# A change to a kernel

A Trainium2 kernel in raw Bass. Each change is traced through the code before it is run; then its result is given, and at the end why.

## The inputs

From the reference program:

~~~python
kernel_name = 'mk_vit_tower_postln_d2_tok_img1024_r4_68bce4'
~~~

The reference program's inputs, by name, type and shape:

~~~text
x: float32 [16, 3, 96, 96]
L0_tok_W: float32 [768, 256]
L0_tok_b: float32 [256]
L0_attn_Wq: float32 [256, 256]
L0_attn_Wk: float32 [256, 256]
L0_attn_Wv: float32 [256, 256]
L0_attn_Wo: float32 [256, 256]
L0_attn_bo: float32 [256]
L0_attn_rel_emb: float32 [32, 16]
L0_ffn_gate_w: bfloat16 [32, 256]
L0_ffn_bias: float32 [32]
L0_ffn_W1: bfloat16 [32, 256, 128]
L0_ffn_W3: bfloat16 [32, 256, 128]
L0_ffn_W2: bfloat16 [32, 128, 256]
L0_ffn_sw1: bfloat16 [128, 256]
L0_ffn_sw3: bfloat16 [128, 256]
L0_ffn_sw2: bfloat16 [256, 128]
L1_attn_w_qkv: float32 [768, 256]
L1_attn_w_out: float32 [256, 256]
L1_attn_b_out: float32 [256]
L1_ffn_phi_w: float32 [2048, 256]
L1_ffn_phi_b: float32 [2048]
L1_ffn_expert_w: float32 [64, 256, 256]
L1_ffn_expert_b: float32 [64, 256]
~~~

## The kernel

This version passes the check below. Parts that the changes do not touch are left out, as marked.

~~~python
from contextlib import ExitStack
import concourse.bass as bass
from concourse import mybir
ALU = mybir.AluOpType
ACT = mybir.ActivationFunctionType
AX = mybir.AxisListType
F32 = mybir.dt.float32
F16 = mybir.dt.float16
BF16 = mybir.dt.bfloat16
U32 = mybir.dt.uint32
P = 128
NIMG, SEQ = 16, 36
TOK = NIMG * SEQ
D = 256
KD = D // P
TILES = -(-TOK // P)
TPAD = TILES * P
LAST = TOK - (TILES - 1) * P
HEADS, DH = 16, 16
HH = HEADS // KD
GROUP = NIMG // 2
GT = GROUP * SEQ
SLOT = 64
PAIRS = NIMG // 2
PATCH_K = 768 // P
NEXP, TOPK, CAP = 32, 4, 256
CHUNKS = [(0, 256), (256, TOK - 256)]
SE, SP = 64, 32
NP_ = SE * SP
NPT = NP_ // P
HALF = NP_ // 2
EPS = 1e-5
SCALE = DH ** -0.5
MOE_W = 2 * KD * P + D
MOE_CHUNK = 3
PARTS = 4
MOE_LAG = 4
PHI_AT = (3, 6, 9, 12)
BIAS_AT = 10
UNITS = 2 * (NEXP + 1)
EW_SLOTS = 32
C_SCALE = 1024.0
W_SCALE = 256.0
SPLIT = ((0, 0), (0, 1), (1, 0))
EW_DMA = 2
BUCKETS = 32
CF = {}
CB = {}
# ... lines 49 to 53 left out
CF_W = _at
# ... lines 55 to 58 left out
CB_W = _at + _at % 2
class Chain:
    def __init__(self, eng, sem):
        self.eng, self.sem, self.n = eng, sem, 0
    def mark(self, ins):
        ins.then_inc(self.sem, 1)
        self.n += 1
        return self.n
    def need(self, n):
        self.eng.wait_ge(self.sem, n)
    def link(self, ins):
        self.need(self.mark(ins))
def build(nc, a, out):
    ctx = ExitStack()
    with ctx:
        def sb(name, shape, dt=F32):
            return ctx.enter_context(nc.sbuf_tensor("sb_" + name, shape, dt))
        def sem(name):
            return ctx.enter_context(nc.semaphore(name))
        bank = [ctx.enter_context(nc.psum_tensor(f"bank{i}", [P, 512], F32)) for i in range(8)]
# ... lines 79 to 95 left out
        stats = sb("stats", [P, 8, 6])
# ... lines 97 to 105 left out
        def carve(at, *shape):
            n = 1
            for s in shape:
                n *= s
            v = r1[:, at:at + n]
            assert at + n <= R1, (at, shape)
            if len(shape) > 1:
                names = "abcdef"[:len(shape)]
                v = v.rearrange("p (" + " ".join(names) + ") -> p " + " ".join(names),
                                **{x: s for x, s in zip(names[1:], shape[1:])})
            return v
        patches = carve(0, PATCH_K, TOK)
        tokw = carve(PATCH_K * TOK, PATCH_K, D)
        BD = carve(0, 4, GROUP, HH, SEQ)
        at = 4 * GROUP * HH * SEQ
# ... lines 121 to 129 left out
        PT = carve(at, 2, HEADS // 2, 2, SEQ); at += 2 * HEADS * SEQ
        sm0 = carve(at, 3, 3, HEADS); at += 9 * HEADS
        at = low
# ... lines 133 to 136 left out
        at = 0
# ... lines 138 to 152 left out
        at = 0
        L = carve(at, TILES, NP_); at += TILES * NP_
        Eb = carve(at, 3, HALF)
        Dp = carve(at + 3 * HALF, 3 * HALF).bitcast(F16).rearrange("p (b j n) -> p b j n", b=3, j=2)
        CT = carve(at, 2 * NPT * P).bitcast(F16).rearrange("p (b j n t) -> p b j n t", b=2, j=2, n=NPT)
        at += 2 * NPT * P
        ebr = [None, carve(at, NPT // 2, D)]; at += NPT // 2 * D
# ... lines 160 to 162 left out
        ebr[0] = carve(at, NPT // 2, D); at += NPT // 2 * D
        smD = carve(at, 2, 2, HALF // SP); at += 4 * HALF // SP
        smC = carve(at, TILES, 3, SP); at += 3 * TILES * SP
        Xs = Yt
        AW_SLOTS, PHI_SLOTS, BIAS_SLOTS = 6, NP_ // D, NP_ // (KD * D)
        LOW = EW_SLOTS - PHI_SLOTS - BIAS_SLOTS - BIAS_SLOTS // 2
        HALF_BIAS = EW_SLOTS - PHI_SLOTS - BIAS_SLOTS // 2
        def slot_floats(e0, e1):
            return ew[:, e0:e1].rearrange("p a b c -> p (a b c)")
# ... lines 172 to 176 left out
        FIRST = LOW + PHI_SLOTS + AW_SLOTS
        AGAIN = FIRST + EW_SLOTS - LOW
        def expert_at(e, n=1):
            if e < LOW:
                return ew[:, e:e + n]
            if e < LOW + PHI_SLOTS:
                return phi_slots[:, e - LOW:e - LOW + n]
            if e < FIRST:
                return aw[:, e - LOW - PHI_SLOTS:e - LOW - PHI_SLOTS + n]
            if e < AGAIN:
                return ew[:, e - FIRST + LOW:e - FIRST + LOW + n]
            return ew[:, e - AGAIN:e - AGAIN + n]
        gT_dram = nc.dram_tensor("gT_scratch", [NEXP, TOK], F32, kind="Internal").ap()
        S = {}
        def s(name):
            if name not in S:
                S[name] = sem(name)
            return S[name]
# ... lines 195 to 201 left out
        ld_eb = [sem(f"ld_eb{i}") for i in range(2)]
# ... lines 203 to 213 left out
        def tiles(t):
            return P if t < TILES - 1 else LAST
        def rows(b, t):
            return bank[b + t // 2][:, (t % 2) * D:(t % 2 + 1) * D]
        def piece(g, dh):
            return dh * 2 + g
        @block.sync
        def _(sp):
# ... lines 222 to 253 left out
            def load_experts(e0, e1):
                for e in range(e0, e1, EW_DMA):
                    i = e // EW_DMA
                    if i >= len(ld_ew):
                        sp.wait_ge(ld_ew[i % len(ld_ew)], 16)
                    sp.dma_start(expert_at(e, EW_DMA).rearrange("p n k h -> p (n k) h"),
                                 ewd[:, e:e + EW_DMA].rearrange("p n k h -> p (n k) h")).then_inc(ld_ew[i % len(ld_ew)], 16)
            def slot_bias(hf):
                for j in range(4):
                    sp.dma_start(ebr[hf][32 * j:32 * j + 32].rearrange("p n d -> p (n d)"),
                                 a["expert_b"][j, hf * NPT // 2 * D:(hf + 1) * NPT // 2 * D]
                                 .partition_broadcast(32)).then_inc(ld_eb[hf], 16)
            sp.dma_start(phib[0:96, :], a["phi_b"].partition_broadcast(96)).then_inc(s("ld_phib"), 16)
            load_experts(0, LOW)
# ... lines 268 to 276 left out
            for n in range(2, NPT):
                e = AGAIN + 4 * (n - 2)
                if e < SE:
                    sp.wait_ge(s("yt_mm"), n - 1)
                    load_experts(e, min(e + 4, SE))
            outs = 0
# ... lines 283 to 289 left out
        def _(pe):
            mm = nc.tensor.matmul
            def proj(b, w, g, dh, src=hT):
                for k in range(KD):
                    m = mm(bank[b][:, 0:GT], aw[:, w, k, dh * P:(dh + 1) * P], src[:, k, g * GT:(g + 1) * GT],
                           start=(k == 0), stop=(k == KD - 1))
                return m
            def values(w, b, signal, first=0):
                for j in range(2):
                    for k in range(KD):
                        m = mm(bank[first + b][:, j * D:(j + 1) * D],
                               xTi[:, k, 4 * b + 2 * j:4 * b + 2 * j + 2, :].rearrange("p i t -> p (i t)"),
                               aw[:, w, k, :], start=(k == 0), stop=(k == KD - 1), skip_group_check=True)
                m.then_inc(s(signal), 1)
            def out_proj(w, signal):
                for t in range(TILES):
                    for k in range(KD):
                        m = mm(rows(0, t), oT[:, k, t * P:(t + 1) * P], aw[:, w, k, :],
                               start=(k == 0), stop=(k == KD - 1), skip_group_check=True)
                    m.then_inc(s(signal), 1)
            def turn(base):
                for t in range(TILES):
                    pe.wait_ge(s("ln_ok"), base + t + 1)
                    for dh in range(KD):
                        to = bank[3 + dh][:, t * P:(t + 1) * P] if t < 4 else bank[5 + dh][:, 0:P]
                        m = nc.tensor.transpose(to, h[:, t, dh * P:(dh + 1) * P], ident)
                m.then_inc(s("lnT_mm"), 1)
# ... lines 317 to 371 left out
            def turn0(i):
                pe.wait_ge(s("p_ok"), i + 1)
                if i == 0:
                    pe.wait_ge(s("v_sb_a"), 4)
                    pe.wait_ge(s("v_sb_d"), 4)
                if i >= 1:
                    pe.wait_ge(s("pt_ok"), i)
                for hp in range(HEADS // 2):
                    m = nc.tensor.transpose(bank[4 + hp // 4][:, (hp % 4) * P:(hp % 4 + 1) * P],
                                            Pb[:, i % 2, hp].rearrange("p a b -> p (a b)"), ident)
                m.then_inc(s("tr_mm"), 1)
            def apply0(i):
                pe.wait_ge(s("pt_ok"), i + 1)
                if i >= 2:
                    pe.wait_ge(s("oT_ok"), i - 1)
                for im in range(2):
                    for hp in range(HEADS // 2):
                        m = mm(bank[6 + i % 2][32 * (hp % 4):32 * (hp % 4) + 32,
                                              (hp // 4) * 2 * SEQ + im * SEQ:(hp // 4) * 2 * SEQ + (im + 1) * SEQ],
                               Vbd[:, 2 * i + im, hp, :], PT[:, i % 2, hp, im, :],
                               start=True, stop=True, skip_group_check=True)
                m.then_inc(s("av_mm"), 1)
# ... lines 394 to 421 left out
            def queue_places():
                pe.wait_ge(s("mask_ok"), 1)
                for t in range(TILES):
                    for j in range(t + 1):
                        m = mm(bank[7][:, t * NEXP:(t + 1) * NEXP], cbv["before" if j == t else "ones"],
                               maskb[:, j, :], start=(j == 0), stop=(j == t), skip_group_check=True)
                m.then_inc(s("pos_mm"), 1)
            def turn_gates():
                pe.wait_ge(s("g_ok"), 1)
                for t in range(TILES):
                    b, o = (7, t * P) if t < 4 else (0, 0)
                    m = nc.tensor.transpose(bank[b][0:NEXP, o:o + P], rsc[:, 5, t, :], ident)
                m.then_inc(s("gT_mm"), 1)
            def up(u):
                e, ch = u // 2, u % 2
                t0, n = CHUNKS[ch]
                pe.wait_ge(ld_moe[e // MOE_CHUNK], 16)
                if u >= 2:
# ... lines 440 to 449 left out
            def down(u):
                e, ch = u // 2, u % 2
                t0, n = CHUNKS[ch]
                pe.wait_ge(s("parts_ok"), u + 1)
                if u == 0:
# ... lines 455 to 528 left out
            pe.wait_ge(s("phib_ok"), 1)
            def logits(u):
                hf, t = u // TILES, u % TILES
                for q in range(2):
                    n = 2 * u + q
                    if n >= 4:
                        pe.wait_ge(s("l_sb"), n - 3)
                    o = hf * HALF + q * 512
                    mm(bank[n % 4][:, :], cbv["ones"][0:96], phib3[0:96, o:o + 512], start=True, stop=False)
                    for k in range(KD):
                        for i, j in SPLIT:
                            m = mm(bank[n % 4][:, :], (xhi, xlo)[i][:, k, t * P:(t + 1) * P],
                                   phip[:, j, k, o:o + 512], start=False, stop=(k == KD - 1 and i == 1))
                    m.then_inc(s("l_mm"), 1)
            def gather(u):
                hf, t = u // TILES, u % TILES
                pe.wait_ge(s("dl_ok"), u + 1)
                if u == 0:
                    pe.wait_ge(s("hl_ok"), 1)
                if u == TILES:
                    pe.wait_ge(s("xt_sb"), 4)
                k = tiles(t)
                for n in range(8):
                    for i, j in SPLIT:
                        m = mm(bank[4 + n // 2][:, (n % 2) * D:(n % 2 + 1) * D],
                               Dp[0:k, u % 3, i, n * P:(n + 1) * P], hp[0:k, t, j, :],
                               start=(t == 0 and n % 2 == 0 and i + j == 0), stop=(t == TILES - 1 and i == 1),
                               skip_group_check=True)
                m.then_inc(s("xt_mm"), 1)
            def slots_in(n):
                pe.wait_ge(s("xtan"), n + 1)
                if n >= 2:
                    pe.wait_ge(s("xtT_sb"), n - 1)
                for k in range(KD):
                    m = nc.tensor.transpose(bank[n % 2][:, k * P:(k + 1) * P], Xs[:, n, k * P:(k + 1) * P], ident)
                m.then_inc(s("xtT_mm"), 1)
            def slots_out(n):
                pe.wait_ge(s("xtT_sb"), n + 1)
                if n >= 2:
                    pe.wait_ge(s("yt_sb"), n - 1)
                for e in range(4 * n, 4 * n + 4, EW_DMA):
                    i = e // EW_DMA
                    pe.wait_ge(ld_ew[i % len(ld_ew)], 16 * (i // len(ld_ew) + 1))
                for k in range(KD):
                    for j in range(4):
                        e = 4 * n + j
                        m = mm(bank[2 + n % 2][32 * j:32 * j + 32, 0:D], XTt[:, n % 2, k, 32 * j:32 * j + 32],
                               expert_at(e)[:, 0, k, :], start=(k == 0), stop=(k == KD - 1), skip_group_check=True)
                m.then_inc(s("yt_mm"), 1)
            def turn_weights(t):
                if t == 0:
                    pe.wait_ge(s("xt_sb"), 8)
                pe.wait_ge(s("nC"), t + 1)
                for b in range(4):
                    if t >= 1:
                        pe.wait_ge(s("ct_lo"), 4 * (t - 1) + b + 1)
                    for q in range(4):
                        n = 4 * b + q
                        m = nc.tensor.transpose(bank[4 + b][:, q * P:(q + 1) * P], L[:, t, n * P:(n + 1) * P], ident)
                    m.then_inc(s("ct_mm"), 1)
            def combine(t):
                pe.wait_ge(s("ct_sb"), 4 * (t + 1))
                pe.wait_ge(s("ct_lo"), 4 * (t + 1))
                if t == 0:
                    pe.wait_ge(s("yh_ok"), NPT)
                    pe.wait_ge(s("yl_ok"), NPT)
                    pe.wait_ge(s("yt_sb"), NPT)
                    pe.wait_ge(s("xtT_sb"), NPT)
                if t >= 2:
                    pe.wait_ge(s("y_sb"), t - 1)
                k = tiles(t)
                for n in range(NPT):
                    for i, j in SPLIT:
                        m = mm(bank[t % 2][0:k, 0:D], CT[:, t % 2, i, n, 0:k], Yp[:, n, j, :],
                               start=(n == 0 and i + j == 0), stop=(n == NPT - 1 and i == 1))
                m.then_inc(s("y_mm"), 1)
            def slots(n0, n1):
                for n in range(n0, n1 + 1):
                    if n < n1:
                        slots_in(n)
                    if n > n0:
                        slots_out(n - 1)
            for u in range(2 * TILES + 3):
                if u < 2 * TILES:
                    logits(u)
                if u >= 3:
                    gather(u - 3)
            pe.wait_ge(s("l_sb"), 4 * TILES)
            slots(0, NPT // 2)
            turn_weights(0)
            slots(NPT // 2, NPT)
            for t in range(1, TILES + 1):
                if t < TILES:
                    turn_weights(t)
                combine(t - 1)
        @block.scalar
        def _(act):
            A = nc.scalar.activation
            def scaled_copies(to, src):
                for hd in range(HH):
                    m = A(to[:, :, hd, :], src, ACT.Copy, scale=c["head"][:, hd:hd + 1])
                return m
            def values_evac(b, im, signal, first=0):
                v = bank[first + b][64 * im:64 * im + 64, :].rearrange("p (j h a d) -> p j h a d", j=2, a=2, d=DH)
                for par in range(2):
                    to = Vbd[64 * par:64 * par + 64, 4 * b:4 * b + 4].rearrange("p (j i) h d -> p j i h d", i=2)
                    m = A(to[:, :, im, :, DH * par:DH * par + DH], v[:, :, :, par, :], ACT.Copy)
                m.then_inc(s(signal), 1)
            def std(n, width):
                act.wait_ge(s("var_ok"), n)
                A(ln[:, 1, 0:width], ln[:, 0, 0:width], ACT.Sqrt).then_inc(s("std_ok"), 1)
# ... lines 640 to 659 left out
            def evac_pt(i):
                act.wait_ge(s("tr_mm"), i + 1)
                if i >= 2:
                    act.wait_ge(s("av_mm"), i - 1)
                for b in range(2):
                    m = A(PT[:, i % 2, 4 * b:4 * b + 4],
                          bank[4 + b][:, :].rearrange("p (h i q) -> p h i q", h=4, i=2)[:, :, :, 0:SEQ], ACT.Copy)
                m.then_inc(s("pt_ok"), 1)
# ... lines 668 to 681 left out
            def unit(u):
                return u % 2, CHUNKS[u % 2][1]
            def silu(u):
                act.wait_ge(s("ab_mm"), u + 1)
                if u >= 2:
                    act.wait_ge(s("p1_ok"), u - 1)
                A(act_s[:, u % 2, 0:unit(u)[1]], bank[3 + 2 * (u % 2)][:, 0:unit(u)[1]], ACT.Silu)\
                    .then_inc(s("silu_ok"), 1)
            def high(u):
                act.wait_ge(s("m_ok"), u + 1)
                if u >= PARTS:
                    act.wait_ge(s("w2_used"), u - PARTS + 1)
                n = unit(u)[1]
                A(parts[:, u % PARTS, 0, 0:n], act_m[:, u % 3, 0:n], ACT.Copy).then_inc(s("hi_ok"), 1)
            def middle(u):
                act.wait_ge(s("rest_ok"), u + 1)
                n = unit(u)[1]
                A(parts[:, u % PARTS, 1, 0:n], act_r[:, u % 2, 0:n], ACT.Copy).then_inc(s("mid_ok"), 1)
# ... lines 700 to 714 left out
            def plain1(u):
                src = Qs[:, 1, u, :].rearrange("p (i t) -> p i t", i=GROUP)
                scaled_copies(BD[:, 2 * u + 1], src).then_inc(s("q1a_ok"), 1)
# ... lines 718 to 753 left out
            A(hp[:, :, 0, :], h[:, :, :], ACT.Copy).then_inc(s("hh_ok"), 1)
            def exp_c(t):
                act.wait_ge(s("sC"), t + 1)
                A(L[:, t, :], L[:, t, :], ACT.Exp).then_inc(s("eC"), 1)
            def slots_tanh(n):
                if n % 8 == 0:
                    act.wait_ge(s("xln"), n // 8 + 1)
                i = n % 8
                A(Xs[:, n, :], Xs[:, n, :], ACT.Tanh, bias=ln[:, 4, i:i + 1], scale=ln[:, 2, i:i + 1])\
                    .then_inc(s("xtan"), 1)
            def slots_turned(n):
                act.wait_ge(s("xtT_mm"), n + 1)
                if n >= 2:
                    act.wait_ge(s("yt_mm"), n - 1)
                A(XTt[:, n % 2].rearrange("p a b -> p (a b)"), bank[n % 2][:, 0:D], ACT.Copy).then_inc(s("xtT_sb"), 1)
            def slots_high(n):
                act.wait_ge(s("yt_sb"), n + 1)
                A(Yp[:, n, 0, :], ebr[n // (NPT // 2)][:, n % (NPT // 2), :], ACT.Copy).then_inc(s("yh_ok"), 1)
            def slots(hf):
                n0 = hf * NPT // 2
                for n in range(n0 - 2, n0 + NPT // 2 + 2):
                    if n0 <= n < n0 + NPT // 2:
                        slots_turned(n)
                    if n + 2 < n0 + NPT // 2:
                        slots_tanh(n + 2)
                    if n - 2 >= n0:
                        slots_high(n - 2)
            def slots_std(hf):
                act.wait_ge(s("xvar"), hf + 1)
                A(ln[:, 1, 0:8], ln[:, 0, 0:8], ACT.Sqrt).then_inc(s("xstd"), 1)
            def weights_turned(t):
                for b in range(4):
                    act.wait_ge(s("ct_mm"), 4 * t + b + 1)
                    if t >= 2 and b == 0:
                        act.wait_ge(s("y_mm"), t - 1)
                    A(CT[:, t % 2, 0, 4 * b:4 * b + 4].rearrange("p a b -> p (a b)"), bank[4 + b][:, :],
                      ACT.Copy, scale=C_SCALE).then_inc(s("ct_sb"), 1)
            def logits_out(u):
                hf, t = u // TILES, u % TILES
                for q in range(2):
                    o = hf * HALF + q * 512
                    act.wait_ge(s("l_mm"), 2 * u + q + 1)
                    A(L[:, t, o:o + 512], bank[(2 * u + q) % 4][:, :], ACT.Copy, scale=1.0 / W_SCALE)\
                        .then_inc(s("l_sb"), 1)
            def exp_d(u):
                act.wait_ge(s("sD"), u + 1)
                A(Eb[:, u % 3, :], Eb[:, u % 3, :], ACT.Exp).then_inc(s("eD"), 1)
            def high_d(u):
                act.wait_ge(s("nD"), u + 1)
                if u >= 3:
                    act.wait_ge(s("xt_mm"), u - 2)
                A(Dp[:, u % 3, 0, :], Eb[:, u % 3, :], ACT.Copy, scale=C_SCALE).then_inc(s("dh_ok"), 1)
            for u in range(2 * TILES + 2):
                if u < 2 * TILES:
                    logits_out(u)
                if 1 <= u <= 2 * TILES:
                    exp_d(u - 1)
                if u >= 2:
                    high_d(u - 2)
            slots_std(0)
            slots(0)
            exp_c(0)
            exp_c(1)
            weights_turned(0)
            slots_std(1)
            slots(1)
            for t in range(1, TILES):
                if t + 1 < TILES:
                    exp_c(t + 1)
                weights_turned(t)
            std(4, TILES)
        @block.vector
        def _(dve):
            V = nc.vector
            ch = Chain(dve, s("dve_chain"))
            link = ch.link
            def layernorm(n0, signal, counts, k_last):
                added = []
                for b in range(3):
                    dve.wait_ge(s(signal), counts[b])
                    w, k = (2, P) if b < 2 else (1, k_last)
                    added.append(ch.mark(V.tensor_tensor(
                        h[0:k, 2 * b:2 * b + w, :], bank[b][0:k, 0:w * D].rearrange("p (t d) -> p t d", t=w),
                        h[0:k, 2 * b:2 * b + w, :], ALU.add)))
                    if b:
                        statistics(2 * b - 2, 2, added[b - 1])
                statistics(TILES - 1, 1, added[2])
                for t in range(TILES):
                    m = V.bn_aggr(mv[:, t, :], stats[:, t, :])
                link(m)
                rstd(n0, TILES, "var_ok", "std_ok")
                for t in range(TILES):
                    V.tensor_scalar(h[:, t, :], h[:, t, :], mv[:, t, 0:1], ln[:, 2, t:t + 1], ALU.subtract,
                                    ALU.mult).then_inc(s("ln_ok"), 1)
            def turned(n):
                dve.wait_ge(s("lnT_mm"), n)
                V.tensor_copy(hT[:, 1, 0:4 * P], bank[4][:, :])
                V.tensor_copy(hT[:, 1, 4 * P:TPAD], bank[6][:, 0:P]).then_inc(s("lnT_sb"), 1)
            def low_rows(n):
                dve.wait_ge(s("lnT_mm"), n)
                for dh in range(KD):
                    dve.wait_ge(s("xhi_ok"), (n - 1) + dh + 1)
                    V.tensor_tensor(xlo[:, dh, 0:4 * P], bank[3 + dh][:, :], xhi[:, dh, 0:4 * P], ALU.subtract)
                    V.tensor_tensor(xlo[:, dh, 4 * P:TPAD], bank[5 + dh][:, 0:P], xhi[:, dh, 4 * P:TPAD],
                                    ALU.subtract).then_inc(s("lnT_sb"), 1)
            def statistics(t0, n, after):
                ch.need(after)
                for t in range(t0, t0 + n):
                    m = V.bn_stats(stats[:, t, :], h[:, t, :])
                ch.link(m)
            def rstd(n, w, sv, ss):
                V.tensor_scalar(ln[:, 0, 0:w], mv[:, 0:w, 1], EPS, None, ALU.add).then_inc(s(sv), 1)
                newton(n, w, ss, sv, n)
            def newton(n, w, ss, sv, nv):
                dve.wait_ge(s(sv), nv)
                dve.wait_ge(s(ss), n)
                link(V.reciprocal(ln[:, 2, 0:w], ln[:, 1, 0:w]))
                link(V.tensor_tensor(ln[:, 3, 0:w], ln[:, 2, 0:w], ln[:, 2, 0:w], ALU.mult))
                link(V.tensor_tensor(ln[:, 3, 0:w], ln[:, 3, 0:w], ln[:, 0, 0:w], ALU.mult))
                link(V.tensor_scalar(ln[:, 3, 0:w], ln[:, 3, 0:w], -0.5, 1.5, ALU.mult, ALU.add))
                link(V.tensor_tensor(ln[:, 2, 0:w], ln[:, 2, 0:w], ln[:, 3, 0:w], ALU.mult))
            def values_evac(b, im, signal, first=0):
                v = bank[first + b][64 * im:64 * im + 64, :].rearrange("p (j h a d) -> p j h a d", j=2, a=2, d=DH)
                for par in range(2):
                    to = Vbd[64 * par:64 * par + 64, 4 * b:4 * b + 4].rearrange("p (j i) h d -> p j i h d", i=2)
                    m = V.tensor_copy(to[:, :, im, :, DH * par:DH * par + DH], v[:, :, :, par, :])
                m.then_inc(s(signal), 1)
            def expand(to, src):
                return V.tensor_tensor(to, src.unsqueeze(2).broadcast_to([P, GROUP, HH, SEQ]),
                                       c["head"].unsqueeze(1).unsqueeze(3).broadcast_to([P, GROUP, HH, SEQ]),
                                       ALU.mult)
# ... lines 885 to 894 left out
            for hf in range(2):
                k0 = hf * (SEQ // 2)
                m = V.tensor_tensor(
                    bias0[:, :, k0:k0 + SEQ // 2],
                    bank[6 + hf][:, 0:SEQ // 2 * HEADS].rearrange("p (k h) -> p h k", h=HEADS),
                    c["cmask"][:, k0:k0 + SEQ // 2].unsqueeze(1).broadcast_to([P, HEADS, SEQ // 2]), ALU.add)
            m.then_inc(s("bias_ok"), 1)
            for i in range(3):
                dve.wait_ge(s("h_tr"), i + 1)
                w = 2 if i < 2 else 1
                V.tensor_tensor(h[:, 2 * i:2 * i + w, :],
                                bank[4 + i % 2][:, 0:w * D].rearrange("p (t d) -> p t d", t=w),
                                attn_b[:, :].unsqueeze(1).broadcast_to([P, w, D]), ALU.add).then_inc(s("h_res"), 1)
            dve.wait_ge(s("hT_mm"), 4)
            for g in range(2):
# ... lines 910 to 912 left out
            def add0(i):
                dve.wait_ge(s("sc_mm"), i + 1)
                if i >= 3:
                    dve.wait_ge(s("p_ok"), i - 2)
                for dh in range(KD):
                    m = V.tensor_tensor(S0[:, i % 3, 8 * dh:8 * dh + 8, :],
                                        bank[2 * (i % 2) + dh][:, 0:288].rearrange("p (h k) -> p h k", h=8),
                                        bias0[:, 8 * dh:8 * dh + 8, :], ALU.add)
                m.then_inc(s("sc_free"), 1)
                dve.wait_ge(s("sc_free"), i + 1)
                V.tensor_reduce(sm0[:, i % 3, 0, :], S0[:, i % 3], AX.X, ALU.max).then_inc(s("mx_ok"), 1)
            def sum0(i):
                dve.wait_ge(s("exp_ok"), i + 1)
                link(V.tensor_reduce(sm0[:, i % 3, 1, :], S0[:, i % 3], AX.X, ALU.add))
                V.reciprocal(sm0[:, i % 3, 2, :], sm0[:, i % 3, 1, :]).then_inc(s("rs_ok"), 1)
            def out0(i):
                dve.wait_ge(s("av_mm"), i + 1)
                V.tensor_copy(oT[:, :, 2 * i * SEQ:2 * (i + 1) * SEQ],
                              bank[6 + i % 2][:, 0:4 * SEQ].rearrange("p (a b) -> p a b", a=KD)).then_inc(s("oT_ok"), 1)
# ... lines 932 to 946 left out
            link(V.tensor_tensor(rsc[:, 2], rsc[:, 1], route_b[:, :].unsqueeze(1).broadcast_to([P, TILES, NEXP]),
                                 ALU.add))
            for t in range(TILES):
                m = V.max(rmax[:, t, :], rsc[:, 2, t, :])
# ... lines 951 to 954 left out
            link(V.tensor_tensor(req, c["iota"].unsqueeze(1).unsqueeze(3).broadcast_to([P, TILES, NEXP, TOPK]),
                                 ridx[:, :, 0:TOPK].bitcast(U32).unsqueeze(2).broadcast_to([P, TILES, NEXP, TOPK]),
                                 ALU.is_equal))
            link(V.tensor_reduce(rsc[:, 3], req, AX.X, ALU.add))
            V.tensor_copy(maskb, rsc[:, 3]).then_inc(s("mask_ok"), 1)
            link(V.tensor_tensor(rsc[:, 4], rsc[:, 1], rsc[:, 3], ALU.mult))
            link(V.tensor_reduce(rsum[:, 0, :], rsc[:, 4], AX.X, ALU.add))
            link(V.tensor_scalar(rsum[:, 0, :], rsum[:, 0, :], 1e-12, None, ALU.max))
            link(V.reciprocal(rsum[:, 1, :], rsum[:, 0, :]))
            link(V.tensor_tensor(rsc[:, 4], rsc[:, 4], rsum[:, 1, :].unsqueeze(2).broadcast_to([P, TILES, NEXP]),
                                 ALU.mult))
# ... lines 966 to 969 left out
            def product(u):
                n = CHUNKS[u % 2][1]
                dve.wait_ge(s("silu_ok"), u + 1)
                if u >= 2:
                    dve.wait_ge(s("m_ok"), u - 1)
                V.tensor_tensor(act_p[:, u % 2, 0:n], bank[4 + 2 * (u % 2)][:, 0:n], act_s[:, u % 2, 0:n],
                                ALU.mult).then_inc(s("p1_ok"), 1)
            def rest(u):
                n = CHUNKS[u % 2][1]
                dve.wait_ge(s("hi_ok"), u + 1)
                V.tensor_tensor(act_r[:, u % 2, 0:n], act_m[:, u % 3, 0:n], parts[:, u % PARTS, 0, 0:n],
                                ALU.subtract).then_inc(s("rest_ok"), 1)
            def low_part(u):
                n = CHUNKS[u % 2][1]
                dve.wait_ge(s("mid_ok"), u + 1)
                V.tensor_tensor(parts[:, u % PARTS, 2, 0:n], act_r[:, u % 2, 0:n], parts[:, u % PARTS, 1, 0:n],
                                ALU.subtract).then_inc(s("parts_ok"), 1)
# ... lines 987 to 996 left out
            def by_image(v):
                return v.rearrange("p (i t) -> p i t", i=GROUP)
            for n in range(8):
                g, dh = n % 2, (n // 2) % 2
# ... lines 1001 to 1010 left out
                link(V.tensor_tensor(swapped, swapped, c["sin"].unsqueeze(1).broadcast_to([P, GROUP, SEQ]), ALU.mult))
                V.tensor_tensor(to, turned_x, swapped, ALU.add).then_inc(s("rope_ok"), 1)
            dve.wait_ge(s("zero_ok"), 6)
            for j in range(4):
                dve.wait_ge(s("v1_mm"), j + 1)
                values_evac(j, 1, "v1_d")
            def plain1(u):
                dve.wait_ge(s("s1_mm"), 4 * (u - 1))
                expand(BD[:, 2 * (u % 2) + 1], Qs[:, 1, u, :].rearrange("p (i t) -> p i t", i=GROUP))\
                    .then_inc(s("q1d_ok"), 1)
            def out1(st):
                u, j = st // 4, st % 4
                g, dh = u // 2, u % 2
                dve.wait_ge(s("av1_mm"), st + 1)
                link(V.reciprocal(dn1[:, st % 2, :], bank[5 + 2 * (st % 2)][:, 0:2 * SEQ]))
                o = (g * GROUP + 2 * j) * SEQ
                V.tensor_tensor(oT[:, dh, o:o + 2 * SEQ], bank[4 + 2 * (st % 2)][:, 0:2 * SEQ], dn1[:, st % 2, :],
                                ALU.mult).then_inc(s("o1_ok"), 1)
# ... lines 1029 to 1050 left out
            for t in range(TILES):
                m = V.tensor_tensor(h[:, t, :], h[:, t, :], attn_b[:, :], ALU.add)
            link(m)
            layernorm(3, "wo1_mm", (2, 4, 5), P)
            low_rows(3)
            def max_c(t, hf):
                V.tensor_reduce(smC[:, t, 2 * hf, :],
                                L[:, t, hf * HALF:(hf + 1) * HALF].rearrange("p (n s) -> p s n", s=SP), AX.X,
                                ALU.max).then_inc(s("pC"), 1)
                if hf:
                    dve.wait_ge(s("pC"), TILES + t + 1)
                    V.tensor_tensor(smC[:, t, 0, :], smC[:, t, 0, :], smC[:, t, 2, :], ALU.max).then_inc(s("mC"), 1)
            def sum_c(t):
                dve.wait_ge(s("eC"), t + 1)
                link(V.tensor_reduce(smC[:, t, 1, :], L[:, t, :].rearrange("p (n s) -> p s n", s=SP), AX.X,
                                     ALU.add))
                link(V.reciprocal(smC[:, t, 1, :], smC[:, t, 1, :]))
                V.tensor_tensor(L[:, t, :].rearrange("p (n s) -> p n s", s=SP),
                                L[:, t, :].rearrange("p (n s) -> p n s", s=SP),
                                smC[:, t, 1, :].unsqueeze(1).broadcast_to([P, SE, SP]),
                                ALU.mult).then_inc(s("nC"), 1)
            def max_d(u):
                hf, t = u // TILES, u % TILES
                dve.wait_ge(s("l_sb"), 2 * u + 2)
                V.tensor_reduce(smD[:, u % 2, 0, :],
                                L[:, t, hf * HALF:(hf + 1) * HALF].rearrange("p (n s) -> p n s", s=SP), AX.X,
                                ALU.max).then_inc(s("mD"), 1)
            def sum_d(u):
                dve.wait_ge(s("eD"), u + 1)
                if u >= 2:
                    dve.wait_ge(s("nD"), u - 1)
                link(V.tensor_reduce(smD[:, u % 2, 1, :], Eb[:, u % 3].rearrange("p (n s) -> p n s", s=SP), AX.X,
                                     ALU.add))
                V.reciprocal(smD[:, u % 2, 1, :], smD[:, u % 2, 1, :]).then_inc(s("rD"), 1)
            def low_d(u):
                dve.wait_ge(s("dh_ok"), u + 1)
                V.scalar_tensor_tensor(Dp[:, u % 3, 1, :], Eb[:, u % 3, :], C_SCALE, Dp[:, u % 3, 0, :], ALU.mult,
                                       ALU.subtract).then_inc(s("dl_ok"), 1)
            def slots_stats(hf):
                dve.wait_ge(s("xt_mm"), TILES * (hf + 1))
                for b in range(4):
                    V.tensor_scalar(Xs[:, 8 * hf + 2 * b:8 * hf + 2 * b + 2, :],
                                    bank[4 + b][:, :].rearrange("p (n d) -> p n d", n=2), -33000.0 * C_SCALE, 65000.0 * C_SCALE,
                                    ALU.max, ALU.min).then_inc(s("xt_sb"), 1)
                dve.wait_ge(s("xt_sb"), 4 * (hf + 1))
            def slots_variance():
                for n in range(8):
                    m = V.bn_stats(stats[:, n, :], Xs[:, slots_at[0] + n, :])
                link(m)
                for n in range(8):
                    m = V.bn_aggr(mv[:, n, :], stats[:, n, :])
                link(m)
                slots_at[0] += 8
                V.tensor_scalar(ln[:, 0, 0:8], mv[:, 0:8, 1], EPS * C_SCALE ** 2, None, ALU.add)\
                    .then_inc(s("xvar"), 1)
            slots_at = [0]
            def slots_norm(hf):
                newton(hf + 1, 8, "xstd", "xvar", hf + 1)
                V.scalar_tensor_tensor(ln[:, 4, 0:8], mv[:, 0:8, 0], -1.0, ln[:, 2, 0:8], ALU.mult, ALU.mult)\
                    .then_inc(s("xln"), 1)
            def slots_out(hf):
                for n in range(hf * NPT // 2, (hf + 1) * NPT // 2):
                    dve.wait_ge(s("yt_mm"), n + 1)
                    if n % (NPT // 2) == 0:
                        dve.wait_ge(ld_eb[hf], 64)
                    b = ebr[hf][:, n % (NPT // 2), :]
                    V.tensor_tensor(b, bank[2 + n % 2][:, 0:D], b, ALU.add)\
                        .then_inc(s("yt_sb"), 1)
            for u in range(2 * TILES + 2):
                if u < 2 * TILES:
                    max_d(u)
                if 1 <= u <= 2 * TILES:
                    sum_d(u - 1)
                if u == TILES + 3:
                    slots_stats(0)
                if u >= 2:
                    low_d(u - 2)
                if u < 2 * TILES:
                    max_c(u % TILES, u // TILES)
                if u == 2 * TILES - 1:
                    slots_variance()
            slots_norm(0)
            def weights_low(t):
                for b in range(4):
                    dve.wait_ge(s("ct_sb"), 4 * t + b + 1)
                    n = slice(4 * b, 4 * b + 4)
                    V.scalar_tensor_tensor(CT[:, t % 2, 1, n].rearrange("p a b -> p (a b)"), bank[4 + b][:, :],
                                           C_SCALE, CT[:, t % 2, 0, n].rearrange("p a b -> p (a b)"), ALU.mult,
                                           ALU.subtract).then_inc(s("ct_lo"), 1)
            slots_out(0)
            sum_c(0)
            slots_stats(1)
            slots_variance()
            slots_norm(1)
            weights_low(0)
            sum_c(1)
            slots_out(1)
            sum_c(2)
            for t in range(TILES):
                k = tiles(t)
                if t + 1 < TILES:
                    weights_low(t + 1)
                if t + 3 < TILES:
                    sum_c(t + 3)
                dve.wait_ge(s("y_mm"), t + 1)
                V.scalar_tensor_tensor(h[0:k, t, :], bank[t % 2][0:k, 0:D], 1.0 / C_SCALE, h[0:k, t, :], ALU.mult,
                                       ALU.add).then_inc(s("y_sb"), 1)
                dve.wait_ge(s("y_sb"), t + 1)
                link(V.bn_stats(stats[:, t, :], h[:, t, :]))
                link(V.bn_aggr(mv[:, t, :], stats[:, t, :]))
            rstd(4, TILES, "var_ok", "std_ok")
            for t in range(TILES):
                V.tensor_scalar(h[:, t, :], h[:, t, :], mv[:, t, 0:1], ln[:, 2, t:t + 1], ALU.subtract,
                                ALU.mult).then_inc(s("fin_ok"), 1)
        @block.gpsimd
        def _(pool):
            G = nc.gpsimd
            pool.wait_ge(s("hT_mm"), 4)
            G.memset(pads[:, 0, :, :, SEQ:SLOT], 0.0).then_inc(s("zero_ok"), 1)
# ... lines 1170 to 1177 left out
            def bcast(v):
                return v.unsqueeze(2).broadcast_to([P, HEADS, SEQ])
            def norm0(i):
                pool.wait_ge(s("rs_ok"), i + 1)
                if i >= 2:
                    pool.wait_ge(s("tr_mm"), i - 1)
                G.tensor_tensor(Pb[:, i % 2].rearrange("p a b c -> p (a b) c")[:, :, 0:SEQ], S0[:, i % 3],
                                bcast(sm0[:, i % 3, 2, :]), ALU.mult).then_inc(s("p_ok"), 1)
# ... lines 1186 to 1211 left out
            def rotated1(u):
                if u >= 2:
                    pool.wait_ge(s("s1_mm"), 4 * (u - 1))
                pool.wait_ge(s("rope_ok"), (1, 3, 2, 4)[u])
                src = Qs[:, 0, u, :].rearrange("p (i t) -> p i t", i=GROUP)
                G.tensor_tensor(BD[:, 2 * (u % 2)], src.unsqueeze(2).broadcast_to([P, GROUP, HH, SEQ]),
                                c["head"].unsqueeze(1).unsqueeze(3).broadcast_to([P, GROUP, HH, SEQ]),
                                ALU.mult).then_inc(s("q1p_ok"), 1)
# ... lines 1220 to 1228 left out
            def by_expert(v):
                return v.rearrange("p (n s) -> p n s", s=SP)
            def sub_d(u):
                hf, t = u // TILES, u % TILES
                pool.wait_ge(s("mD"), u + 1)
                if u >= 3:
                    pool.wait_ge(s("dl_ok"), u - 2)
                G.tensor_tensor(by_expert(Eb[:, u % 3]), by_expert(L[:, t, hf * HALF:(hf + 1) * HALF]),
                                smD[:, u % 2, 0, :].unsqueeze(2).broadcast_to([P, HALF // SP, SP]),
                                ALU.subtract).then_inc(s("sD"), 1)
            def norm_d(u):
                pool.wait_ge(s("rD"), u + 1)
                G.tensor_tensor(by_expert(Eb[:, u % 3]), by_expert(Eb[:, u % 3]),
                                smD[:, u % 2, 1, :].unsqueeze(2).broadcast_to([P, HALF // SP, SP]),
                                ALU.mult).then_inc(s("nD"), 1)
            def sub_c(t):
                pool.wait_ge(s("mC"), t + 1)
                pool.wait_ge(s("sD"), TILES + t + 1)
                G.tensor_tensor(by_expert(L[:, t, :]), by_expert(L[:, t, :]),
                                smC[:, t, 0, :].unsqueeze(1).broadcast_to([P, SE, SP]),
                                ALU.subtract).then_inc(s("sC"), 1)
            pool.wait_ge(s("hh_ok"), 1)
# ... lines 1251 to 1258 left out
            def slots_low(n):
                pool.wait_ge(s("yh_ok"), n + 1)
                G.tensor_tensor(Yp[:, n, 1, :], ebr[n // (NPT // 2)][:, n % (NPT // 2), :], Yp[:, n, 0, :],
                                ALU.subtract).then_inc(s("yl_ok"), 1)
            for t in range(1, TILES):
                sub_c(t)
            for n in range(NPT):
                slots_low(n)
def vit_tower(nc, *args):
    build(nc, dict(zip(NAMES, args[:-1])), args[-1])
NAMES = ["patches", "tok_w", "tok_b", "wq0", "wk0", "wv0", "wo0", "bo0", "rel_emb", "gate_w", "route_b", "moe_w",
         "wq1", "wk1", "wv1", "wo1", "bo1", "phi_w", "phi_b", "expert_w", "expert_b", "cf", "cb"]
def constants(np):
    cf = np.zeros((P, CF_W), np.float32)
    cb = np.zeros((P, CB_W), np.float32)
    def f(n):
        return cf[:, CF[n][0]:CF[n][0] + CF[n][1]]
    def b(n):
        return cb[:, CB[n][0]:CB[n][0] + CB[n][1]]
    p = np.arange(P)
    f("ident")[:] = np.eye(P)
# ... lines 1280 to 1297 left out
    for part in range(3):
        for i in range(BUCKETS):
            b("bucket")[part * BUCKETS + i] = (bucket == i)
    return cf, cb
def kernel(**inputs):
    import numpy as _np
# ... lines 1304 to 1309 left out
    def expert(w1, w3, w2):
        n = w1.shape[0]
        up = [w.reshape(n, KD, P, P).transpose(0, 2, 1, 3).reshape(n, P, KD * P) for w in (w1, w3)]
        return _np.concatenate(up + [w2], axis=2)
    qkv = i["L1_attn_w_qkv"].T
    q1, k1, v1 = qkv[:, 0:D], qkv[:, D:2 * D], qkv[:, 2 * D:3 * D]
    cf, cb = constants(_np)
    host = {
# ... lines 1318 to 1328 left out
        "expert_w": i["L1_ffn_expert_w"],
        "expert_b": i["L1_ffn_expert_b"].reshape(NPT, 4, D).transpose(1, 0, 2).reshape(4, NPT * D),
        "cf": cf, "cb": cb.astype(i["L0_ffn_gate_w"].dtype),
    }
    nc = _bacc.Bacc("TRN2", target_bir_lowering=False, num_devices=1)
    arrays, args = {}, []
    for name in NAMES:
        v = _np.ascontiguousarray(host[name])
        arrays[f"in_{name}_dram"] = v
        args.append(nc.dram_tensor(f"in_{name}_dram", v.shape, _mybir.dt.from_np(v.dtype), kind="ExternalInput").ap())
    out = nc.dram_tensor("out_0_dram", (TOK, D), _mybir.dt.float32, kind="ExternalOutput").ap()
    vit_tower(nc, *args, out)
    r = _run(nc, [arrays], core_ids=[0])
    return r.results[0]["out_0_dram"].reshape(NIMG, SEQ, D)
~~~

## The check

Each version is built for the chip and then run in the instruction-level simulator with its race detector on. The run must end, and the outputs must be finite and agree with the reference within bounds. A version can fail by a data race, a semaphore race, a deadlock, NaN or inf, wrong values, a read of memory that it has not written, or a refusal by the build. The simulator fills memory that was never written with NaN and refuses most reads of bytes that still belong to an earlier tile.

## Change 1, to the kernel above

~~~diff
--- before.py
+++ after.py
@@ -609,14 +609,17 @@
                     if n > n0:
                         slots_out(n - 1)
             for u in range(2 * TILES + 3):
-                if u < 2 * TILES:
+                if u < 2 * TILES - 1:
                     logits(u)
+                if u == 2 * TILES - 2:
+                    logits(u + 1)
                 if u >= 3:
                     gather(u - 3)
             pe.wait_ge(s("l_sb"), 4 * TILES)
             slots(0, NPT // 2)
+            slots(NPT // 2, NPT - 3)
             turn_weights(0)
-            slots(NPT // 2, NPT)
+            slots(NPT - 3, NPT)
             for t in range(1, TILES + 1):
                 if t < TILES:
                     turn_weights(t)
@@ -769,7 +772,7 @@
             def slots_high(n):
                 act.wait_ge(s("yt_sb"), n + 1)
                 A(Yp[:, n, 0, :], ebr[n // (NPT // 2)][:, n % (NPT // 2), :], ACT.Copy).then_inc(s("yh_ok"), 1)
-            def slots(hf):
+            def slots(hf, beside):
                 n0 = hf * NPT // 2
                 for n in range(n0 - 2, n0 + NPT // 2 + 2):
                     if n0 <= n < n0 + NPT // 2:
@@ -778,6 +781,8 @@
                         slots_tanh(n + 2)
                     if n - 2 >= n0:
                         slots_high(n - 2)
+                    if n in beside:
+                        beside[n]()
             def slots_std(hf):
                 act.wait_ge(s("xvar"), hf + 1)
                 A(ln[:, 1, 0:8], ln[:, 0, 0:8], ACT.Sqrt).then_inc(s("xstd"), 1)
@@ -808,18 +813,16 @@
                     logits_out(u)
                 if 1 <= u <= 2 * TILES:
                     exp_d(u - 1)
+                if u == 2 * TILES:
+                    slots_std(0)
                 if u >= 2:
                     high_d(u - 2)
-            slots_std(0)
-            slots(0)
-            exp_c(0)
-            exp_c(1)
+            slots(0, {0: lambda: exp_c(0), 5: lambda: slots_std(1)})
+            slots(1, {9: lambda: exp_c(1), 13: lambda: exp_c(2)})
             weights_turned(0)
-            slots_std(1)
-            slots(1)
             for t in range(1, TILES):
-                if t + 1 < TILES:
-                    exp_c(t + 1)
+                if t + 2 < TILES:
+                    exp_c(t + 2)
                 weights_turned(t)
             std(4, TILES)
         @block.vector
@@ -1064,7 +1067,9 @@
                 dve.wait_ge(s("eC"), t + 1)
                 link(V.tensor_reduce(smC[:, t, 1, :], L[:, t, :].rearrange("p (n s) -> p s n", s=SP), AX.X,
                                      ALU.add))
-                link(V.reciprocal(smC[:, t, 1, :], smC[:, t, 1, :]))
+                return ch.mark(V.reciprocal(smC[:, t, 1, :], smC[:, t, 1, :]))
+            def norm_c(t, summed):
+                ch.need(summed)
                 V.tensor_tensor(L[:, t, :].rearrange("p (n s) -> p n s", s=SP),
                                 L[:, t, :].rearrange("p (n s) -> p n s", s=SP),
                                 smC[:, t, 1, :].unsqueeze(1).broadcast_to([P, SE, SP]),
@@ -1086,49 +1091,48 @@
                 dve.wait_ge(s("dh_ok"), u + 1)
                 V.scalar_tensor_tensor(Dp[:, u % 3, 1, :], Eb[:, u % 3, :], C_SCALE, Dp[:, u % 3, 0, :], ALU.mult,
                                        ALU.subtract).then_inc(s("dl_ok"), 1)
-            def slots_stats(hf):
+            def slots_clip(hf):
                 dve.wait_ge(s("xt_mm"), TILES * (hf + 1))
                 for b in range(4):
                     V.tensor_scalar(Xs[:, 8 * hf + 2 * b:8 * hf + 2 * b + 2, :],
                                     bank[4 + b][:, :].rearrange("p (n d) -> p n d", n=2), -33000.0 * C_SCALE, 65000.0 * C_SCALE,
                                     ALU.max, ALU.min).then_inc(s("xt_sb"), 1)
-                dve.wait_ge(s("xt_sb"), 4 * (hf + 1))
-            def slots_variance():
-                for n in range(8):
-                    m = V.bn_stats(stats[:, n, :], Xs[:, slots_at[0] + n, :])
-                link(m)
+            def slots_stats(n0, n1):
+                dve.wait_ge(s("xt_sb"), 4 * (n0 // 8 + 1))
+                for n in range(n0, n1):
+                    m = V.bn_stats(stats[:, n % 8, :], Xs[:, n, :])
+                return ch.mark(m)
+            def slots_variance(hf, last):
+                ch.need(last)
                 for n in range(8):
                     m = V.bn_aggr(mv[:, n, :], stats[:, n, :])
                 link(m)
-                slots_at[0] += 8
                 V.tensor_scalar(ln[:, 0, 0:8], mv[:, 0:8, 1], EPS * C_SCALE ** 2, None, ALU.add)\
                     .then_inc(s("xvar"), 1)
-            slots_at = [0]
             def slots_norm(hf):
                 newton(hf + 1, 8, "xstd", "xvar", hf + 1)
                 V.scalar_tensor_tensor(ln[:, 4, 0:8], mv[:, 0:8, 0], -1.0, ln[:, 2, 0:8], ALU.mult, ALU.mult)\
                     .then_inc(s("xln"), 1)
-            def slots_out(hf):
-                for n in range(hf * NPT // 2, (hf + 1) * NPT // 2):
-                    dve.wait_ge(s("yt_mm"), n + 1)
-                    if n % (NPT // 2) == 0:
-                        dve.wait_ge(ld_eb[hf], 64)
-                    b = ebr[hf][:, n % (NPT // 2), :]
-                    V.tensor_tensor(b, bank[2 + n % 2][:, 0:D], b, ALU.add)\
-                        .then_inc(s("yt_sb"), 1)
+            def slot_out(n):
+                hf = n // (NPT // 2)
+                dve.wait_ge(s("yt_mm"), n + 1)
+                if n % (NPT // 2) == 0:
+                    dve.wait_ge(ld_eb[hf], 64)
+                b = ebr[hf][:, n % (NPT // 2), :]
+                V.tensor_tensor(b, bank[2 + n % 2][:, 0:D], b, ALU.add).then_inc(s("yt_sb"), 1)
             for u in range(2 * TILES + 2):
                 if u < 2 * TILES:
                     max_d(u)
                 if 1 <= u <= 2 * TILES:
                     sum_d(u - 1)
                 if u == TILES + 3:
-                    slots_stats(0)
+                    slots_clip(0)
                 if u >= 2:
                     low_d(u - 2)
                 if u < 2 * TILES:
                     max_c(u % TILES, u // TILES)
                 if u == 2 * TILES - 1:
-                    slots_variance()
+                    slots_variance(0, slots_stats(0, 8))
             slots_norm(0)
             def weights_low(t):
                 for b in range(4):
@@ -1137,21 +1141,30 @@
                     V.scalar_tensor_tensor(CT[:, t % 2, 1, n].rearrange("p a b -> p (a b)"), bank[4 + b][:, :],
                                            C_SCALE, CT[:, t % 2, 0, n].rearrange("p a b -> p (a b)"), ALU.mult,
                                            ALU.subtract).then_inc(s("ct_lo"), 1)
-            slots_out(0)
-            sum_c(0)
-            slots_stats(1)
-            slots_variance()
-            slots_norm(1)
+            slots_clip(1)
+            for n in range(NPT // 2):
+                slot_out(n)
+                if n < 4:
+                    last = slots_stats(8 + 2 * n, 10 + 2 * n)
+                if n == 4:
+                    slots_variance(1, last)
+                if n == 6:
+                    slots_norm(1)
+            for n in range(NPT // 2, NPT):
+                slot_out(n)
+                t, at = (n - NPT // 2) // 4, n % 4
+                if at == 0:
+                    summed = sum_c(t)
+                if at == 2:
+                    norm_c(t, summed)
             weights_low(0)
-            sum_c(1)
-            slots_out(1)
-            sum_c(2)
+            norm_c(2, sum_c(2))
             for t in range(TILES):
                 k = tiles(t)
                 if t + 1 < TILES:
                     weights_low(t + 1)
                 if t + 3 < TILES:
-                    sum_c(t + 3)
+                    norm_c(t + 3, sum_c(t + 3))
                 dve.wait_ge(s("y_mm"), t + 1)
                 V.scalar_tensor_tensor(h[0:k, t, :], bank[t % 2][0:k, 0:D], 1.0 / C_SCALE, h[0:k, t, :], ALU.mult,
                                        ALU.add).then_inc(s("y_sb"), 1)
~~~

### Trace

1. The hunks in order.
 - PE main loop: `logits(9)` moves ahead of `gather(5)`. PE slots are split into 0..7, 8..12, `turn_weights(0)`, 13..15. Banks 0 to 7 are touched.
 - ACT `slots(hf, beside)`: callbacks run at the end of a trip. `slots_std(0)` moves to u = 10, `slots_std(1)` to n = 5, and `exp_c(0..2)` into the slot loops.
 - DVE `sum_c` is split and gains `norm_c` (`smC`, `L`, `dve_chain`, `nC`).
 - DVE `slots_stats` becomes `slots_clip` plus `slots_stats(n0, n1)`. `slots_variance` takes a chain count, and `slot_out(n)` handles one slot.
 - DVE order: `slots_clip(1)` comes before any `slot_out`. Statistics follow n = 0..3, variance n = 4, norm n = 6. Sum/norm of C fall at n = 8/10 and 12/14, and tile 2 follows `weights_low(0)`.

2. Constants: TOK = 576, so TILES = 5; NPT = 16, HALF = 1024.

3. PE loop. u = 0..8 run `logits(u)`; u = 8 also runs `logits(9)`; u = 9 runs none. All ten units appear once, in order. Does `logits(9)` before `gather(5)` make a cycle? Its n = 18, 19 wait `l_sb` 15 and 16, from ACT `logits_out(7)`. ACT gets there after `high_d(4)`, which needs `nD` 5 and `xt_mm` 2. `gather(0..4)` were issued by PE u = 7, so no cycle. Banks 2 and 3 (18 % 4, 19 % 4) are freed by those same `l_sb` counts.

4. `gather(5)` waits `xt_sb` 4, from `slots_clip(0)` at DVE u = 8. That trip needs `l_sb` 18 (PE `logits(8)`), `eD` 8 and `xt_mm` 5. None needs `gather(5)`. Banks 4 to 7 are overwritten only after the clip reads them.

5. ACT u = 10: `exp_d(9)`, `slots_std(0)`, `high_d(8)`. The std waits `xvar` 1, raised at the end of DVE u = 9. That trip needs `l_sb` 20, `eD` 9, `dh_ok` 8 (`low_d(7)`) and `pC` 10. ACT supplied all its parts by u = 9. DVE u = 10 wants `eD` 10, already issued, then `dh_ok` 9 from `high_d(8)`, which no longer has anything to wait for on DVE. Closed.

6. Half 0 of the slots. ACT trips -2..9: trip 0 does `slots_turned(0)`, `slots_tanh(2)`, `exp_c(0)`. The latter waits `sC` 1, for which `sub_c(0)` needs `mC` 1 and `sD` 6, both from the logits loop. The call of `sub_c(0)` lies in omitted lines and is unchanged.
 ACT trip 5 ends in `slots_std(1)`, waiting `xvar` 2. DVE raises it at n = 4 after `slot_out(4)`, needing `yt_mm` 5. PE `slots_out(4)` needs `xtT_sb` 5 (ACT trip 4) and `yt_sb` 3. PE `slots_in(5)` before it needs `xtan` 6 (ACT trip 3) and `xtT_sb` 4. No edge leads back to trip 5's std.
 DVE n = 6 waits `xstd` 2, then n = 7 gives `yt_sb` 8 for ACT `slots_high(7)` in trip 9. That is consistent.

7. Does `slots_norm(1)` overwrite `ln[:, 2]` and `ln[:, 4]` while half 0's tanh reads them? `slots_tanh(7)` runs in ACT trip 5, before the std in that trip. The Trainium skill's PSUM page says ScalarE's queue is strict FIFO, and `newton` waits `xstd` 2 before its first write to `ln[:, 2]`. The order of the calls is what matters, and 7 is the last reader. `ln[:, 0]` is rewritten at n = 4, after DVE waited `xstd` 1, so `slots_std(0)` has read it. `ln[:, 1]` is rewritten by ACT after `xvar` 2, behind the linked reciprocal of `newton(1, ...)`.

8. `stats` and `mv`. `slots_stats(8, 10)` rewrites entries 0 and 1 after the half-0 `bn_aggr` was linked. Pairs (8,10), (10,12), (12,14), (14,16) cover entries 0..7. `last` is the mark of the pair 14, 15; `ch.need(last)` waits for the chain count, and earlier marks on the same queue precede it. In `slots_variance(0, slots_stats(0, 8))` the wait follows at once. `mv` is rewritten at n = 4 behind `slots_norm(0)`'s DVE read.

9. `Xs` rows 8..15 are clipped after `xt_mm` 10 and `xt_sb` 8 is waited before `bn_stats`. ACT then holds rows 0..7 only; `slots_tanh(8)` waits `xln` 2. Could `slots_clip(1)`, now ahead of `slot_out(0)`, hit aliased bytes? `Eb`, `Dp`, `CT` and `ebr[1]` lie below the row area; the carve lines of `Yt` and `Yp` are omitted, so nothing is claimed of them beyond that.

10. Half 1. PE `slots(8, 13)` finishes `slots_out(12)`, whose `xtT_sb` 13 is ACT trip 12, and `yt_sb` 11 is DVE n = 10. Then `turn_weights(0)` waits `xt_sb` 8 and `nC` 1. DVE at n = 8 runs `sum_c(0)` (`eC` 1, issued long before), at n = 10 `norm_c(0)`; `slot_out(10)` needs `yt_mm` 11, before the turn on PE. At t = 0 there is no `ct_lo` wait and nothing from ACT, so PE proceeds to `slots_in(13)`, for which ACT trip 11 gave `xtan` 14. ACT trip 13 wants `xtT_mm` 14, which follows.
 DVE n = 12 wants `eC` 2: `exp_c(1)` at ACT trip 9, `sC` 2. n = 14 wants `yt_mm` 15, from PE `slots(13, 16)`. No ring.

11. `sum_c`/`norm_c`. Reduce is linked, the reciprocal marked, and `ch.need(summed)` stands before the multiply reads `smC[:, t, 1]`. No other code rewrites it between n = 8 and 10. The multiply raises `nC` in order t = 0..4.

12. Tail. ACT `weights_turned(0)` follows slots(1): `ct_mm` 1..4 are issued. DVE `weights_low(0)`, then `sum_c(2)` on `eC` 3 (ACT trip 13). ACT t = 1 runs `exp_c(3)` then turn 1; t = 2 runs `exp_c(4)`. DVE t = 0: `weights_low(1)` needs `ct_sb` 8, PE `turn_weights(1)` has `nC` 2; then `eC` 4. DVE t = 1: `ct_sb` 12 needs `nC` 3 and `y_mm` 1; then `eC` 5. `nC` 4 and 5 precede PE's turns 3 and 4. All five tiles are exponentiated once.

13. Banks. Transposes of turn 0 use 4 to 7, slots 13..15 use 0 to 3, so no shared bank. `combine(0)` still waits `xtT_sb`, `yt_sb`, `yh_ok` and `yl_ok` at 16. The waits of the removed `slots_out(hf)` survive in `slot_out(n)`, `ld_eb` 64 at n = 0 and 8 included.

14. Weighing: operands and engines are unchanged in kind, and arithmetic is identical. The riskiest new access is `slots_norm(1)`'s write of `ln[:, 2]` beside half 0's tanh, closed by `dve.wait_ge(s(ss), n)` with `slots_std(1)` behind `slots_tanh(7)`. The omitted SP and Pool lines carry the remaining doubt. The forecast is that the version should pass.

Verdict before the run: it passes the check (chance of passing: 91 in 100).

### Result

The version passed the check.

## Why change 1 passed

A near version deadlocked:

~~~text
DeadlockException: Deadlock detected!
simulate(): machine quiescent with 45 timeline(s) still parked — deadlock:
  core 0 I-227: parked on SemWait { wait: SyncWait { sync_type: semaphore, id: 252, ant_name: Some("fin_ok"), wait_mode: sem_ge_imm, wait_value: Some(1), wait_reg: None }, receive_overhead_ns: 0 }
  core 0 I-2949: parked on SemWait { wait: SyncWait { sync_type: semaphore, id: 229, ant_name: Some("nC"), wait_mode: sem_ge_imm, wait_value: Some(1), wait_reg: None }, receive_overhead_ns: 29 }
~~~

From that version to this one:

~~~diff
--- before.py
+++ after.py
@@ -618,6 +618,7 @@
             pe.wait_ge(s("l_sb"), 4 * TILES)
             slots(0, NPT // 2)
+            slots(NPT // 2, NPT - 3)
             turn_weights(0)
-            slots(NPT // 2, NPT)
+            slots(NPT - 3, NPT)
             for t in range(1, TILES + 1):
                 if t < TILES:
~~~

The fragile place is PE's `turn_weights(0)`, which stops at `pe.wait_ge(s("nC"), t + 1)`, that is `nC` 1. After the change DVE raises `nC` 1 only in `norm_c(t, summed)` at n = 10, behind `slot_out(8)`, `slot_out(9)` and `slot_out(10)`. The last of these waits `yt_mm` 11. PE must therefore have issued `slots_out(10)` before it stops at the turn. The line `slots(NPT // 2, NPT - 3)` runs slots 8 to 12, so `yt_mm` can reach 13 first.

The near version lacks that line. PE finishes slots 0 to 7 and parks with `yt_mm` at 8. DVE parks in `slot_out(8)`, which needs 9, and `nC` stays 0. The message shows I-2949 parked on `nC` with wait_value 1; this is likely PE's turn wait, though no engine is named. I-227, parked on `fin_ok` 1, is downstream, since the final DVE loop raises it.

In the old kernel `sum_c(0)` stood right after `slots_out(0)`, so `nC` 1 needed only `yt_mm` 8, and turning before slot 8 was safe. The rule is a cycle of waits. It is read from the code, and the message agrees with it.

The trace in hindsight. The forecast was right. Step 10 decided it: `norm_c(0)` at n = 10 needs `yt_mm` 11, "before the turn on PE". Recounted, PE reaches 13 there. The trace did not say what happens if the turn comes earlier, but it named the wait that matters.

Step 9 rested on left-out lines: "lie below the row area" needs the carve of `Yt`, which is not printed. Step 6 also relied on the unprinted call of `sub_c(0)`.

The pass settles, for the simulator, the doubt about the omitted SP and Pool lines and about the placement of `Xs`. A run on the chip is not run.

To carry over. When a semaphore increment moves to a later point among another engine's loop trips, recount the highest value its producer now needs, and check that the waiting engine issues that much work before its wait.
